# A change to a kernel

A Trainium2 kernel in raw Bass. Each change is traced through the code before it is run; then its result is given, and at the end why.

## The inputs

The reference program's inputs, by name, type and shape:

~~~text
x: float32 [4, 512, 512]
fside_BxSx1_0: float32 [4, 512, 1]
cond_2048: float32 [4, 512]
L1_cond_ada_w: float32 [512, 3072]
L1_cond_ada_b: float32 [3072]
L1_cond_qkv_w: float32 [512, 6144]
L1_cond_qkv_b: float32 [6144]
L1_cond_out_w: float32 [2048, 512]
L1_cond_out_b: float32 [512]
L1_cond_ffn_w1: float32 [512, 2048]
L1_cond_ffn_b1: float32 [2048]
L1_cond_ffn_w2: float32 [2048, 512]
L1_cond_ffn_b2: float32 [512]
~~~

## The kernel

This version passes the check below. Parts that the changes do not touch are left out, as marked.

~~~python
from contextlib import ExitStack
import numpy as np
import concourse.bass as bass
from concourse import mybir
F32 = mybir.dt.float32
F32R = mybir.dt.float32r
I32 = mybir.dt.int32
U16 = mybir.dt.uint16
BF16 = mybir.dt.bfloat16
F16 = mybir.dt.float16
ALU = mybir.AluOpType
ACT = mybir.ActivationFunctionType
AX = mybir.AxisListType
P = 128
B, T, D = 4, 512, 512
H, DH = 16, 128
F = 2048
KTOP = 5120
EPS = 1e-6
SCALE = DH ** -0.5
C = D // P
NT = T // P
KC = F // P
HALF = 1024
QUAD = 4
NHALF = 48
NQKV = 24
NUNIT = 12
STEPS = 32
LEVEL = 16
NCOUNT = T * T // P // 2
EXACT = "counts up to 2048 are exact in float16"
FIRST_TOTAL = 5
HEAD_STEPS = H - FIRST_TOTAL
ROWS = (slice(0, T // 2), slice(T // 2, T))
Y_PIECES = C + 1
LNS = 3
BANKS = {"out": (7, 4, 5, 6, 7), "mlp_out": (6, 4, 5, 7), "mlp_in": (4, 5, 6, 7, 0, 1, 2)}
TURNS = len(BANKS["mlp_in"])
MLP_IN_BANK_FREE = [1 + max(f for f in range(KC) if BANKS["mlp_in"][f % TURNS] == bank) for bank in BANKS["mlp_out"]]
TOP_BIT = float(1 << (LEVEL - 1))
BIG = float(1 << (LEVEL + 1))
FIRST_V, FIRST_S = 992, 1056
SHORT = P * FIRST_S // 2 - KTOP + 0.5
CONSTS = 6
COLS = {}
_at = 0
for _name, _n in (("bq", H), ("bk", H), ("bv", H), ("ob", C), ("b1", KC), ("b2", C),
                  ("ada_b", 6 * C), ("s", B * NT), ("cond", C * B)):
    COLS[_name] = (_at, _at + _n)
    _at += _n
NCOLS = _at
def bisection_slots():
    places = [("out", u, r) for u in range(1, 4) for r in range(4)][2:-4]
    places += [("mlp_in", u, r) for u in range(4) for r in range(4) if (u or r == 3) and (u < 3 or r)]
    places += [("mlp_out", u, r) for u in range(4) for r in range(4)]
    del places[LEVEL - HEAD_STEPS]
    return {place: HEAD_STEPS + n for n, place in enumerate(places[:STEPS - HEAD_STEPS])}
SLOTS = bisection_slots()
RANK_SLOT = ("mlp_out", 1, 1)
LN1_SLOT = ("mlp_out", 3, 2)
ADA_STEP = 8
FAR = float(1 << 20)
def places():
    place = {}
    for q in range(QUAD):
        for j in range(2):
            place[v_half(q, j)] = (0, j)
    for h in range(H):
        place[qk_half(h)] = (1, h % 2)
    for unit in range(NUNIT):
        for j in range(2):
            place[unit_half(unit, j)] = (unit % 2, j)
    return place
def v_half(q, j):
    return j if q == 0 else 4 + 6 * (q - 1) + j
def qk_half(h):
    if h < 2:
        return 2 + h
    if h < 14:
        return 4 + 6 * ((h - 2) // 4) + 2 + (h - 2) % 4
    return 24 + h - 14
def unit_half(unit, j):
    return 22 + j if unit == 0 else NQKV + 2 * unit + j
PLACE = places()
PLACES = [(region, half) for region in range(2) for half in range(2)]
def turns():
    turn, uses = {}, dict.fromkeys(PLACES, 0)
    for n in range(NHALF):
        turn[n] = uses[PLACE[n]]
        uses[PLACE[n]] += 1
    return turn, uses
TURN, USES = turns()
PRE = tuple([v_half(1, 0), v_half(1, 1)] + [unit_half(u, j) for u in (6, 7, 8) for j in range(2)])
EARLY = 4
ORDER = [n for n in range(EARLY)] + list(PRE) + [n for n in range(EARLY, NHALF) if n not in PRE]
AT = {n: k for k, n in enumerate(ORDER)}
AHEAD = EARLY + len(PRE)
DESKS = 3
def before_in_place(n, among):
    return sum(m in among for m in range(n) if PLACE[m] == PLACE[n])
GELU_LAG, LOW_LAG = 2, 3
def mlp_place(n):
    return ("mlp_in", n // 4, n % 4) if n < KC else ("mlp_out", 0, n - KC)
def is_t0(t):
    return isinstance(t, int) and t == 0
def count_split(t):
    return FIRST_V if is_t0(t) else NCOUNT
def is_first(b):
    return isinstance(b, int) and b == 0
def block_kernel(nc, x, cond, weights, ada_w, cols, out):
    ctx = ExitStack()
    with ctx:
        here = [(nc.sbuf_base + 31) // 32 * 32]
        def at(name, shape, dt, offset):
            return nc.alloc_sbuf_tensor_at(name, shape, dt, offset=offset)
        def room(nbytes):
            offset = here[0]
            here[0] += (nbytes + 31) // 32 * 32
            assert here[0] <= nc.sbuf_usable_end, here[0]
            return offset
        def new(name, shape, dt):
            n = 4 if dt in (F32, F32R, I32) else 2
            for s in shape[1:]:
                n *= s
            return at(name, shape, dt, room(n))
# ... lines 127 to 134 left out
        qk = new("qk", [P, 2, 2, T], F32R)
        act_at = room(2 * KC * T * 4)
        act = at("act", [P, 2, KC, T], F32R, act_at)
        adaw = at("adaw", [P, C, 6 * D], F32, act_at)
        prob_at = room(NT * T * 4)
# ... lines 140 to 160 left out
        before = new("before", [P, P], F16)
# ... lines 162 to 191 left out
        def col(name, i):
            return small[:, COLS[name][0] + i:COLS[name][0] + i + 1]
        scratch = nc.dram_tensor("split_weights", (NHALF, P, 2, HALF), F32, kind="Internal").ap()
        bank = [ctx.enter_context(nc.psum_tensor(f"bank{i}", [P, 512], F32)) for i in range(8)]
        def total(step):
            return bank[6 if step < HEAD_STEPS else 3]
        def sem(name):
            return ctx.enter_context(nc.semaphore(name))
# ... lines 200 to 217 left out
        y2_done, y2_gated, y2_back, out_ready = (sem("y2_done"), sem("y2_gated"), sem("y2_back"),
                                                 sem("out_ready"))
# ... lines 220 to 230 left out
        STORE_CREDIT = 16
# ... lines 232 to 235 left out
        def seq(view, b):
            return view[b] if isinstance(b, int) else view[bass.ds(b, 1)].rearrange("a p n -> (a p) n")
        def wait_apart(eng, signal, value):
            eng.wait_ge(signal, value)
            eng.sem_inc(waits_met, 1)
        desk_saved = [sem(f"desk_saved{i}") for i in range(DESKS)]
        def desk(k):
            turn = (k - EARLY) % DESKS
            if turn == 2:
                return qk[:, :, :, :].rearrange("p a s t -> p (a s t)").rearrange("p (s n) -> p s n", s=2)
            at = turn * 2 * HALF
            return xT[:, :, :, :].rearrange("p a c t -> p (a c t)")[:, at:at + 2 * HALF]\
                .rearrange("p (s n) -> p s n", s=2)
        def w_credit(place):
            return USES[place] - sum(PLACE[n] == place for n in PRE)
        def w_place(n):
            region, half = PLACE[n]
            return w[:, region, :, half * HALF:(half + 1) * HALF].bitcast(F32)
        def w_wait(eng, b, n):
            if is_first(b) and n in PRE:
                eng.wait_ge(w_in[PLACE[n]], 16 * (w_credit(PLACE[n]) + before_in_place(n, PRE) + 1))
            elif is_first(b):
                eng.wait_ge(w_ready, AT[n] + 1)
            else:
                eng.wait_ge(w_in[PLACE[n]], b * (16 * USES[PLACE[n]]) + 16 * (TURN[n] + 1))
        @block.sync
        def _(sp):
            def save_split(k):
                n = ORDER[k]
                sp.wait_ge(w_ready, k + 1)
                if n in PRE:
                    sp.dma_start(scratch[n], desk(k).bitcast(F32)).then_inc(desk_saved[(k - EARLY) % DESKS], 16)
                else:
                    sp.dma_start(scratch[n], w_place(n)).then_inc(w_saved[PLACE[n]], 16)
            def load_raw(lo, hi):
                for k in range(lo, hi):
                    if k >= 2:
                        sp.wait_ge(w_ready, k - 1)
                    sp.dma_start(wraw[:, k % 2, :], weights[ORDER[k]]).then_inc(raw_in[k % 2], 16)
                    if k >= 2:
                        save_split(k - 2)
            def load_ahead(n, freed, count):
                wait_apart(sp, freed, count)
                sp.wait_ge(w_saved[PLACE[n]], 16 * before_in_place(n, ORDER[:EARLY] + ORDER[AHEAD:]))
                sp.dma_start(w_place(n), scratch[n]).then_inc(w_in[PLACE[n]], 16)
            def load_split(b, n, freed, count):
                wait_apart(sp, freed, count)
                sp.dma_start(w_place(n), scratch[n]).then_inc(w_in[PLACE[n]], 16)
            def load_v(b, q):
                for j in range(2):
                    if q:
                        load_split(b, v_half(q, j), v_done, b * H + QUAD * q)
                    else:
                        load_split(b, v_half(q, j), y2_done, b * C + (Y2_CREDIT - 1))
            def load_qk(b, h):
                if h >= 2:
                    load_split(b, qk_half(h), k_done, b * H + (h - 1))
                else:
                    load_split(b, qk_half(h), y2_done, b * C + Y2_CREDIT)
            def load_unit_half(b, u, half):
# ... lines 296 to 304 left out
                elif u < 10:
                    load_split(b, n, f_done, b * KC + 4 * (u - 5))
                else:
                    load_split(b, n, y2_done, b * C + (Y2_CREDIT + u - 9))
            def load_unit(b, u):
                for half in range(2):
                    load_unit_half(b, u, half)
            def load_x(b):
                sp.dma_start(rank, seq(x_seq, b)).then_inc(xn_in, 16)
                row = cond[b:b + 1, :] if isinstance(b, int) else cond[bass.ds(b, 1), :]
                sp.dma_start(tb[:, :], row.to_broadcast([P, T])).then_inc(tb_in, 16)
            def load_x_again(b):
                sp.dma_start(xr[:, :, :].rearrange("p i d -> p (i d)"), seq(x_seq, b)).then_inc(xr_in, 16)
            def store(b):
                wait_apart(sp, out_ready, b + 1)
                sp.dma_start(seq(out_seq, b), x2[:, :, :].rearrange("p i d -> p (i d)"))\
                    .then_inc(out_stored, 16)
            def store_last(signal, columns):
                wait_apart(sp, signal, B)
                sp.dma_start(out[B - 1].rearrange("(p i) d -> p i d", p=P)[:, :, columns], x2[:, :, columns])\
                    .then_inc(out_stored, 16)
# ... lines 326 to 389 left out
        def _(pool):
# ... lines 391 to 396 left out
            nc.gpsimd.memset(offset[:, :], float(SHORT // P))
            pool.drain()
            nc.gpsimd.memset(offset[0:1, :], SHORT - SHORT // P * (P - 1)).then_inc(consts_ready, 1)
            pool.wait_ge(ident_zero, 2)
# ... lines 401 to 404 left out
            def clear_diagonal(t, *tiles):
                for i in tiles:
                    wait_apart(pool, adj_ready, t * NT + i + 1)
                    nc.gpsimd.affine_select(out=adj[:, i, :], in_=adj[:, i, :], compare_op=ALU.not_equal,
                                            fill=minus_inf, base=-i, pattern=[[1, T]],
                                            channel_multiplier=-NT).then_inc(diag_done, 1)
            def split_lo(k):
                region, half = PLACE[ORDER[k]]
                span = slice(half * HALF, (half + 1) * HALF)
                pool.wait_ge(w_hi, k + 1)
                nc.gpsimd.tensor_tensor(w[:, region, 1, span], wraw[:, k % 2, :],
                                        w[:, region, 0, span].bitcast(F32), ALU.subtract)\
                    .then_inc(w_ready, 1)
            def split_early(k):
                region, half = PLACE[ORDER[k]]
                pool.wait_ge(raw_in[k % 2], 16 * (k // 2 + 1))
                nc.gpsimd.tensor_copy(w[:, region, 0, half * HALF:(half + 1) * HALF], wraw[:, k % 2, :])\
                    .then_inc(w_hi, 1)
                split_lo(k)
            def split_on_desk(k):
                turn = (k - EARLY) // DESKS
                if turn:
                    pool.wait_ge(desk_saved[(k - EARLY) % DESKS], 16 * turn)
                pool.wait_ge(raw_in[k % 2], 16 * (k // 2 + 1))
                nc.gpsimd.tensor_copy(desk(k)[:, 0, :], wraw[:, k % 2, :]).then_inc(w_hi, 1)
                pool.wait_ge(w_hi, k + 1)
                nc.gpsimd.tensor_tensor(desk(k)[:, 1, :], wraw[:, k % 2, :], desk(k)[:, 0, :].bitcast(F32),
                                        ALU.subtract).then_inc(w_ready, 1)
            def finish_modulation():
                ada_b = small[:, COLS["ada_b"][0]:COLS["ada_b"][1]]
                pool.wait_ge(ada_raw, 1)
                nc.gpsimd.tensor_tensor(ada[:, :, :], ada[:, :, :],
                                        ada_b.unsqueeze(2).to_broadcast([P, 6 * C, B]), ALU.add)
                pool.drain()
                for part in (1, 4):
                    nc.gpsimd.tensor_scalar(ada[:, part * C:(part + 1) * C, :], ada[:, part * C:(part + 1) * C, :],
                                            1.0, None, ALU.add)
                pool.drain()
                nc.gpsimd.tensor_copy(ada1[:, :], ada[:, 0:2 * C, 0]).then_inc(ada_ready, 1)
            def first_sequence():
                for k in range(AHEAD, NHALF):
                    if ORDER[k] == qk_half(4):
                        clear_diagonal(1, 0, 1)
                    if ORDER[k] == qk_half(5):
                        clear_diagonal(1, 2, 3)
                    split_lo(k)
# ... lines 451 to 461 left out
        def _(act_e):
            def topk_exp(t):
                for i in range(NT):
                    act_e.wait_ge(xmax_ready, t * NT + (i + 1))
                    nc.scalar.activation(adj[:, i, :], adj[:, i, :], ACT.Exp, bias=nxmax[:, i:i + 1],
                                         accum_out=nxsum[:, i:i + 1]).then_inc(xexp_done, 1)
            def topk_count(t, step):
                at = count_split(t)
                src = keys16[:, at:, 1] if step < LEVEL else low[:, at:]
                act_e.wait_ge(cand_ready, t * (STEPS + 1) + (step + 1))
                with nc.allow_low_precision(reason=EXACT):
                    nc.scalar.activation(passed_s[:, :2 * NCOUNT - at], src, ACT.Sign, bias=cand[:, :], scale=-1.0,
                                         accum_out=cnt_s[:, :]).then_inc(counted_s, 1)
            def topk_sides(t):
                act_e.wait_ge(cand_ready, t * (STEPS + 1) + STEPS + 1)
                with nc.allow_low_precision(reason=EXACT):
                    nc.scalar.activation(signs[:, :], low[:, :], ACT.Sign, bias=cand[:, :], scale=-1.0,
                                         accum_out=sign_sum[:, :]).then_inc(signs_summed, 1)
                nc.scalar.mul(far_cand[:, :], cand[:, :], -FAR).then_inc(far_ready, 1)
                act_e.wait_ge(far_ready, t * 2 + 1)
                act_e.wait_ge(ties_counted, t + 1)
                nc.scalar.activation(low[:, :], low[:, :], ACT.Identity, bias=far_cand[:, :], scale=FAR)\
                    .then_inc(far_ready, 1)
            def ln_root(k, lo=0, hi=NT):
                act_e.wait_ge(var_ready, k + 1)
                nc.scalar.activation(std[:, lo:hi], var[:, lo:hi], ACT.Sqrt).then_inc(std_ready, 1)
            def ln_hi(k, shift, scale1, rows=slice(0, T)):
                for c in range(C):
                    act_e.wait_ge(zt_done, k * C + (c + 1))
                    nc.scalar.activation(xT[:, 0, c, rows], bank[c][:, rows], ACT.Identity,
                                         bias=shift[:, c:c + 1], scale=scale1[:, c:c + 1]).then_inc(xt_hi, 1)
                    nc.scalar.activation(tmp[:, c, rows], bank[c][:, rows], ACT.Identity,
                                         bias=shift[:, c:c + 1], scale=scale1[:, c:c + 1]).then_inc(xt_full, 1)
            def split_hi(b, n, freed, count):
                if not is_first(b) or AT[n] < AHEAD:
                    return
                region, half = PLACE[n]
                act_e.wait_ge(freed, count)
                k = AT[n]
                if TURN[n]:
                    act_e.wait_ge(w_saved[PLACE[n]], 16 * before_in_place(n, ORDER[:EARLY] + ORDER[AHEAD:]))
                act_e.wait_ge(raw_in[k % 2], 16 * (k // 2 + 1))
                nc.scalar.copy(w[:, region, 0, half * HALF:(half + 1) * HALF], wraw[:, k % 2, :])\
                    .then_inc(w_hi, 1)
            def split_v(b, q, *halves_of_it):
                for j in halves_of_it or (0, 1):
                    if q:
                        split_hi(b, v_half(q, j), v_done, b * H + QUAD * q)
                    else:
                        split_hi(b, v_half(q, j), y2_done, b * C + (Y2_CREDIT - 1))
            def split_qk(b, h):
                if h >= 2:
                    split_hi(b, qk_half(h), k_done, b * H + (h - 1))
                else:
                    split_hi(b, qk_half(h), y2_done, b * C + Y2_CREDIT)
            def split_unit(b, u, *halves_of_it):
                for half in halves_of_it or (0, 1):
# ... lines 519 to 525 left out
                    elif u < 10:
                        split_hi(b, n, f_done, b * KC + 4 * (u - 5))
                    else:
                        split_hi(b, n, y2_done, b * C + (Y2_CREDIT + u - 9))
            def v_part(b, idx):
                act_e.wait_ge(v_done, b * H + (idx + 1))
                if idx == QUAD:
                    act_e.wait_ge(out_stored, b * 16 + STORE_CREDIT)
                bk = bank[4 + idx] if idx < 4 else bank[7]
                nc.scalar.copy(v[:, (idx // 4) % 2, 0, idx % 4, :], bk[:, :]).then_inc(v_hi, 1)
            def qk_part(b, h):
                act_e.wait_ge(q_done, b * H + (h + 1))
                nc.scalar.activation(qk[:, 0, 0, :], bank[4 if h else 1][:, :], ACT.Identity,
                                     bias=col("bq", h))\
                    .then_inc(q_hi, 1)
                act_e.wait_ge(k_done, b * H + (h + 1))
                nc.scalar.activation(qk[:, 1, 0, :], bank[5 if h else 2][:, :], ACT.Identity,
                                     bias=col("bk", h))\
                    .then_inc(k_hi, 1)
# ... lines 545 to 571 left out
            def refill(b, h, half):
                if h in (3, 7):
                    split_v(b, h // QUAD + 2, half)
                elif h == 11:
                    split_unit(b, 0, half)
            def sequence(b, last=False):
# ... lines 578 to 587 left out
                def next_count(place):
                    step = SLOTS.get(place)
                    if not last and step is not None:
                        if step + 1 < STEPS:
                            topk_count(b + 1, step + 1)
                        else:
                            topk_sides(b + 1)
# ... lines 595 to 608 left out
                split_unit(b, 5, 1)
                for n in range(KC + GELU_LAG):
                    next_count(mlp_place(n))
                    f = n - GELU_LAG
                    if f < 0:
                        continue
                    act_e.wait_ge(f_done, b * KC + (f + 1))
                    if f >= 4:
                        act_e.wait_ge(h_lo, b * KC + (f - 3))
                    bk = bank[BANKS["mlp_in"][f % TURNS]]
                    nc.scalar.activation(tmp[:, f % 4, :], bk[:, :], ACT.Gelu,
# ... lines 620 to 661 left out
        def _(dve):
            V = nc.vector
            def count(t, step):
                end = count_split(t)
                src = keys16[:, :end, 1] if step < LEVEL else low[:, :end]
                with nc.allow_low_precision(reason=EXACT):
                    V.tensor_scalar(passed_v[:, :end], src, cand[:, :], None, op0=ALU.is_ge, op1=ALU.add,
                                    accum_out=cnt_v[:, :]).then_inc(counted_v, 1)
                if is_t0(t):
                    far = TOP_BIT / (1 << step % LEVEL) / 2
                    V.tensor_scalar(bounds[:, 0:1], cand[:, :], -far, None, ALU.add)
                    V.tensor_scalar(bounds[:, 1:2], cand[:, :], far, None, ALU.add)
                    dve.drain()
            def start_level(t, step):
                V.memset(cand[:, :], TOP_BIT - 0.5).then_inc(cand_ready, 1)
                dve.drain()
                count(t, step)
            def topk_rowmax(t):
                if t:
                    dve.wait_ge(xn_in, t * 16)
                for i in range(NT):
                    if not t:
                        dve.wait_ge(x0_in[i], 16)
                    V.tensor_reduce(nxmax[:, i:i + 1], adj[:, i, :], AX.X, ALU.max, negate=True)\
                        .then_inc(xmax_ready, 1)
                dve.wait_ge(small_in, 16)
                src = small[:, COLS["s"][0]:COLS["s"][1]].rearrange("p (b i) -> p b i", b=B)
                V.tensor_scalar(scur[:, :], src[:, t, :], float(np.float32(T ** -0.5)), None, ALU.mult)
            def topk_adj(t, lo, hi):
                dve.wait_ge(xexp_done, t * NT + hi)
                V.reciprocal(rinv[:, lo:hi], nxsum[:, lo:hi])
                dve.drain()
                V.tensor_tensor(factor[:, lo:hi], rinv[:, lo:hi], scur[:, lo:hi], ALU.mult)
                dve.drain()
                dve.wait_ge(tb_in, t * 16 + 16)
                for i in range(lo, hi):
                    V.scalar_tensor_tensor(adj[:, i, :], tb[:, :], factor[:, i:i + 1], adj[:, i, :],
                                           ALU.mult, ALU.mult).then_inc(adj_ready, 1)
                dve.drain()
            def topk_keys(t, lo, hi):
                for i in range(lo, hi):
                    dve.wait_ge(diag_done, t * NT + i + 1)
                    part = keys[:, i * T:(i + 1) * T]
                    V.tensor_scalar(flip, part, 31, -(1 << 31), ALU.arith_shift_right, ALU.bitwise_or)
                    dve.drain()
                    V.tensor_tensor(part, part, flip, ALU.bitwise_xor)
                    dve.drain()
            def topk_step(t, step):
                topk_move(t, step)
                if step % LEVEL != LEVEL - 1:
                    count(t, step + 1)
            def topk_move(t, step):
                dve.wait_ge(total_ready, t * STEPS + (step + 1))
                bit = TOP_BIT / (1 << step % LEVEL)
                if is_t0(t):
                    move = V.tensor_scalar(cand[:, :], total(step)[:, 0:1], bounds[:, 0:1], bounds[:, 1:2],
                                           ALU.max, ALU.min)
                else:
                    V.tensor_scalar(step_up[:, :], total(step)[:, 0:1], float(KTOP - P * NCOUNT // 2) - 0.5, bit,
                                    ALU.is_gt, ALU.mult)
                    dve.drain()
                    move = V.tensor_scalar(cand[:, :], cand[:, :], step_up[:, :], -bit / 2, ALU.add, ALU.add)
                if step != LEVEL - 1:
                    move.then_inc(cand_ready, 1)
                dve.drain()
                if step == LEVEL - 1:
                    V.tensor_scalar(low[:, :], keys16[:, :, 1], cand[:, :], float(1 << 17),
                                    ALU.subtract, ALU.mult)
                    dve.drain()
                    V.tensor_tensor(low[:, :], low[:, :], keys16[:, :, 0], ALU.add)
                    dve.drain()
                    start_level(t, step + 1)
                elif step == STEPS - 1:
                    with nc.allow_low_precision(reason=EXACT):
                        V.tensor_scalar(eqm[:, :], low[:, :], cand[:, :], None, op0=ALU.is_equal, op1=ALU.add,
                                        accum_out=n_eq[:, :]).then_inc(ties_counted, 1)
                    dve.drain()
            def topk_mask(t):
                V.tensor_tensor_scan(rank, eqm[:, :], eqm[:, :], 0.0, ALU.add, ALU.max)
                dve.wait_ge(ranks_ready, t + 1)
                V.tensor_scalar(need[:, :], bank[3][:, 0:1], -1.0, float(KTOP - P * NT * T // 2), ALU.mult, ALU.add)
                dve.drain()
                dve.wait_ge(far_ready, t * 2 + 2)
                dve.wait_ge(xr_in, t * 16 + 16)
                V.scalar_tensor_tensor(eqm[:, :], rank, need[:, :], low[:, :], ALU.subtract, ALU.is_le)
                dve.drain()
                V.tensor_tensor(xm[:, :, :].rearrange("p i d -> p (i d)"),
                                xr[:, :, :].rearrange("p i d -> p (i d)"), eqm[:, :], ALU.add)\
                    .then_inc(xm_ready, 1)
                dve.drain()
            def row_stats(src, part, lo, hi, tiles=range(NT)):
                for i in tiles:
                    V.bn_stats(stats[:, i, part, :], src[:, i, lo:hi])
            def normalise(k, src, parts, lo=0, hi=NT):
                dve.drain()
                for i in range(lo, hi):
                    V.bn_aggr(meanvar[:, i, :], stats[:, i, 0:parts, :].rearrange("p a s -> p (a s)"))
                dve.drain()
                V.tensor_scalar(var[:, lo:hi], meanvar[:, lo:hi, 1], EPS, None, ALU.add).then_inc(var_ready, 1)
                dve.wait_ge(std_ready, k + 1)
                V.reciprocal(rstd[:, lo:hi], std[:, lo:hi])
                dve.drain()
                V.tensor_tensor(newt[:, lo:hi], rstd[:, lo:hi], rstd[:, lo:hi], ALU.mult)
                dve.drain()
                V.scalar_tensor_tensor(newt[:, lo:hi], newt[:, lo:hi], -0.5, var[:, lo:hi], ALU.mult, ALU.mult)
                dve.drain()
                V.scalar_tensor_tensor(rstd[:, lo:hi], newt[:, lo:hi], 1.5, rstd[:, lo:hi], ALU.add, ALU.mult)
                dve.drain()
                for i in range(lo, hi):
                    V.tensor_scalar(z[:, i, :], src[:, i, :], meanvar[:, i, 0:1], rstd[:, i:i + 1],
                                    ALU.subtract, ALU.mult).then_inc(z_ready, 1)
            def modulate_lo(k, rows=slice(0, T)):
                for c in range(C):
                    dve.wait_ge(xt_full, k * C + (c + 1))
                    dve.wait_ge(xt_hi, k * C + (c + 1))
                    V.tensor_tensor(xT[:, 1, c, rows], tmp[:, c, rows], xT[:, 0, c, rows].bitcast(F32),
                                    ALU.subtract).then_inc(xt_lo, 1)
            def v_part(b, idx):
                dve.wait_ge(v_hi, b * H + (idx + 1))
                bk = bank[4 + idx] if idx < 4 else bank[7]
                V.tensor_tensor(v[:, (idx // 4) % 2, 1, idx % 4, :], bk[:, :],
                                v[:, (idx // 4) % 2, 0, idx % 4, :].bitcast(F32), ALU.subtract).then_inc(v_lo, 1)
            def biased_lo(dst, src, bias, hi):
                return V.scalar_tensor_tensor(dst, src, bias, hi.bitcast(F32), ALU.add, ALU.subtract)
            def qk_part(b, h):
                dve.wait_ge(q_hi, b * H + (h + 1))
                biased_lo(qk[:, 0, 1, :], bank[4 if h else 1][:, :], col("bq", h), qk[:, 0, 0, :]).then_inc(q_lo, 1)
                dve.wait_ge(k_hi, b * H + (h + 1))
                biased_lo(qk[:, 1, 1, :], bank[5 if h else 2][:, :], col("bk", h), qk[:, 1, 0, :]).then_inc(k_lo, 1)
            def topk_under_head(t, h):
                if h == 0:
                    topk_rowmax(t)
                elif h == 1:
                    topk_adj(t, 0, 2)
                elif h == 2:
                    topk_adj(t, 2, NT)
                    topk_keys(t, 0, 1)
                elif h == 3:
                    topk_keys(t, 1, 3)
                elif h == 4:
                    topk_keys(t, 3, NT)
                    start_level(t, 0)
                elif h >= FIRST_TOTAL:
                    count(t, h + 1 - FIRST_TOTAL)
            def head(b, h, last):
                tile = h * NT
                for i in range(NT + 1):
                    if i < NT:
                        dve.wait_ge(scores, b * (H * NT) + (tile + i + 1))
                        V.reduce_max(rowmax[:, i:i + 1], bank[i][:, :], AX.X)
                    if i:
                        dve.wait_ge(exp_done, b * (H * NT) + (tile + i))
                        V.reciprocal(rinv[:, i - 1:i], rowsum[:, i - 1:i])
                    dve.drain()
                    if i < NT:
                        V.tensor_scalar(nbias[:, i:i + 1], rowmax[:, i:i + 1], -SCALE, None, ALU.mult)\
                            .then_inc(nbias_ready, 1)
                    if i:
                        V.tensor_scalar(prob[:, i - 1, :], prob[:, i - 1, :], rinv[:, i - 1:i], None, ALU.mult)\
                            .then_inc(prob_ready, 1)
                if FIRST_TOTAL <= h and not last:
                    topk_move(b + 1, h - FIRST_TOTAL)
                if h + 1 < H:
                    qk_part(b, h + 1)
                for j in range(NT):
                    dve.wait_ge(pt_hi, b * (H * NT) + (tile + j + 1))
                    V.tensor_tensor(probT[:, 1, j, :], bank[j][:, :], probT[:, 0, j, :].bitcast(F32),
                                    ALU.subtract).then_inc(pt_lo, 1)
                if not last:
                    topk_under_head(b + 1, h)
                if h + QUAD < H:
                    v_part(b, h + QUAD)
                dve.wait_ge(o_hi, b * H + (h + 1))
                biased_lo(act[:, 1, h, :], bank[6][:, :], col("bv", h), act[:, 0, h, :]).then_inc(o_lo, 1)
            def gate(gated, u, bias, gates, bk, rows=slice(0, T)):
                V.tensor_scalar(yT[:, u, rows], bk[:, rows], col(bias, u), gates[:, u:u + 1],
                                ALU.add, ALU.mult).then_inc(gated, 1)
            def hidden_lo(b, f):
                dve.wait_ge(h_hi, b * KC + (f + 1))
                V.tensor_tensor(act[:, 1, f, :], tmp[:, f % 4, :], act[:, 0, f, :].bitcast(F32),
                                ALU.subtract).then_inc(h_lo, 1)
            def sequence(b, last=False):
                src = ada[:, 2 * C:6 * C, b] if isinstance(b, int) else \
                    ada[:, 2 * C:6 * C, bass.ds(b, 1)].rearrange("p c a -> p (c a)")
                V.tensor_copy(ada2[:, :], src)
                for idx in range(3):
                    v_part(b, idx)
                qk_part(b, 0)
                v_part(b, 3)
                for h in range(H):
                    head(b, h, last)
                def step_at(place):
                    if not last and place in SLOTS:
                        topk_step(b + 1, SLOTS[place])
                def attn_gate(u, half=0):
                    dve.wait_ge(y_done, b * Y_PIECES + (u + 1 + half))
                    gate(y_gated, u, "ob", ada2[:, 0:C], bank[BANKS["out"][u + half]],
                         ROWS[half] if u == C - 1 else slice(0, T))
                def mlp_gate(u):
                    dve.wait_ge(y2_done, b * C + (u + 1 + Y2_CREDIT))
                    gate(y2_gated, u, "b2", ada2[:, 3 * C:4 * C], bank[BANKS["mlp_out"][u]])
                def add_back(u, base, lo=0, hi=NT):
                    part = slice(u * P, (u + 1) * P)
                    return V.tensor_tensor(x2[:, lo:hi, part], base[:, lo:hi, part],
                                           bank[u][:, lo * P:hi * P].rearrange("p (i j) -> p i j", i=hi - lo),
                                           ALU.add)
                def attn_add(u, half=0):
                    dve.wait_ge(y_back, b * Y_PIECES + (u + 1 + half))
                    if u < C - 1:
                        return add_back(u, xm)
                    return add_back(u, xm, half * NT // 2, (half + 1) * NT // 2)
                def add_masked(i):
                    V.tensor_tensor(x2[:, i, :], x2[:, i, :], xm[:, i, :], ALU.add)
                def mlp_add(u):
                    dve.wait_ge(y2_back, b * C + (u + 1))
                    return add_back(u, x2)
                step_at(("out", 1, 2))
                attn_gate(0)
                step_at(("out", 1, 3))
                attn_gate(1)
                for r in range(4):
                    step_at(("out", 2, r))
                    if r in (1, 2):
                        attn_add(r - 1)
                attn_gate(2)
                attn_gate(3, 0)
                attn_add(2)
                attn_add(3, 0)
                dve.drain()
                row_stats(x2, 0, 0, D, range(0, NT // 2))
                normalise(b * LNS + 1, x2, 1, 0, NT // 2)
                attn_gate(3, 1)
                attn_add(3, 1).then_inc(y_added, 1)
                dve.drain()
                row_stats(x2, 0, 0, D, range(NT // 2, NT))
                modulate_lo(b * LNS + 1, ROWS[0])
                normalise(b * LNS + 2, x2, 1, NT // 2, NT)
                modulate_lo(b * LNS + 2, ROWS[1])
                for n in range(KC + LOW_LAG):
                    step_at(mlp_place(n))
                    if n >= KC:
                        add_masked(n - KC)
                    if n >= LOW_LAG:
                        hidden_lo(b, n - LOW_LAG)
                for u in range(4):
                    for r in range(4):
                        if u and r == 0:
                            mlp_gate(u - 1)
                        if 4 * u + r >= LOW_LAG:
                            step_at(("mlp_out", u, r))
                        if LOW_LAG <= 4 * u + r < NT:
                            add_masked(r)
                        if (u, r) == (1, 2):
                            mlp_add(0)
                        if u == 3 and r == 0:
                            mlp_add(1)
                            mlp_add(2).then_inc(y2_added, 1)
                        if not last and ("mlp_out", u, r) == RANK_SLOT:
                            next_modulation(b + 1)
                            topk_mask(b + 1)
                            row_stats(xm, 0, 0, D)
                            normalise(b * LNS + LNS, xm, 1)
                if not last:
                    modulate_lo(b * LNS + LNS)
                mlp_gate(3)
                mlp_add(3).then_inc(out_ready, 1)
            def next_modulation(t):
                src = ada[:, 0:2 * C, t] if isinstance(t, int) else \
                    ada[:, 0:2 * C, bass.ds(t, 1)].rearrange("p c a -> p (c a)")
                V.tensor_copy(ada1[:, :], src)
            topk_rowmax(0)
            topk_adj(0, 0, 2)
            topk_adj(0, 2, NT)
            topk_keys(0, 0, NT)
            start_level(0, 0)
            for step in range(STEPS):
                topk_step(0, step)
            topk_mask(0)
            row_stats(xm, 0, 0, D)
            normalise(0, xm, 1)
            modulate_lo(0)
            V.memset(newt[:, :], 0.0).then_inc(o_lo, 1)
            dve.wait_ge(ada_ready, 1)
            sequence(0)
            for b in range(1, B - 1):
                sequence(b)
            sequence(B - 1, last=True)
        @block.tensor
        def _(pe):
            def mm3(dst, w_hi_ap, w_lo_ap, x_hi_ap, x_lo_ap, first, last):
                pe.matmul(dst, w_hi_ap, x_hi_ap, start=first, stop=False)
                pe.matmul(dst, w_hi_ap, x_lo_ap, start=False, stop=False)
                return pe.matmul(dst, w_lo_ap, x_hi_ap, start=False, stop=last)
            def take_total(t, step):
                if is_t0(t) and step:
                    pe.wait_ge(cand_ready, step + 1)
                weight_v, weight_s = (big, minus_half_big) if is_t0(t) else (ones, minus_half)
                if is_t0(t):
                    pe.matmul(total(step)[:, 0:1], big[:, :], offset[:, :], start=True, stop=False)
                pe.wait_ge(counted_v, t * STEPS + (step + 1))
                pe.wait_ge(counted_s, t * STEPS + (step + 1))
                pe.matmul(total(step)[:, 0:1], weight_v[:, :], cnt_v[:, :], start=not is_t0(t), stop=False)
                pe.matmul(total(step)[:, 0:1], weight_s[:, :], cnt_s[:, :], start=False, stop=True)\
                    .then_inc(total_ready, 1)
            def take_ranks(t):
                pe.wait_ge(ties_counted, t + 1)
                pe.wait_ge(signs_summed, t + 1)
                pe.matmul(bank[3][:, 0:1], minus_half[:, :], n_eq[:, :], start=True, stop=False)
                pe.matmul(bank[3][:, 0:1], before[:, :], n_eq[:, :], start=False, stop=False)
                pe.matmul(bank[3][:, 0:1], minus_half[:, :], sign_sum[:, :], start=False, stop=True)\
                    .then_inc(ranks_ready, 1)
            def transpose_z(k, tiles=range(NT), chunks=range(C)):
                for i in tiles:
                    pe.wait_ge(z_ready, k * NT + (i + 1))
                    for c in chunks:
                        ins = pe.transpose(bank[c][:, i * P:(i + 1) * P], z[:, i, c * P:(c + 1) * P], ident[:, :])
                        if i == tiles[-1]:
                            ins.then_inc(zt_done, 1)
            def v_mm(bk, m, c):
                part, rows = slice(c * T, (c + 1) * T), slice(m * P, (m + 1) * P)
                return mm3(bk[:, :], xT[:, 0, c, rows], xT[:, 1, c, rows], w[:, 0, 0, part], w[:, 0, 1, part],
                           c == 0, c == C - 1)
            def first_v_tiles(b):
                for c in range(C):
                    if c % 2 == 0:
                        w_wait(pe, b, v_half(0, c // 2))
                    part = slice(c * T, (c + 1) * T)
                    pe.wait_ge(xt_hi, b * (LNS * C) + (c + 1))
                    for m in range(NT - 1):
                        x_hi = xT[:, 0, c, m * P:(m + 1) * P]
                        pe.matmul(bank[4 + m][:, :], x_hi, w[:, 0, 0, part], start=c == 0, stop=False)
                        pe.matmul(bank[4 + m][:, :], x_hi, w[:, 0, 1, part], start=False, stop=False)
                    pe.wait_ge(xt_lo, b * (LNS * C) + (c + 1))
                    for m in range(NT - 1):
                        ins = pe.matmul(bank[4 + m][:, :], xT[:, 1, c, m * P:(m + 1) * P], w[:, 0, 0, part],
                                        start=False, stop=c == C - 1)
                        if c == C - 1:
                            ins.then_inc(v_done, 1)
            def v_tile(b, idx):
                q, m = idx // 4, idx % 4
                if idx >= QUAD:
                    pe.wait_ge(v_lo, b * H + idx)
                for c in range(C):
                    if m == 0 and c % 2 == 0:
                        w_wait(pe, b, v_half(q, c // 2))
                    ins = v_mm(bank[7], m, c)
                ins.then_inc(v_done, 1)
            def qk_proj(b, h):
                w_wait(pe, b, qk_half(h))
                for which, done in ((0, q_done), (1, k_done)):
                    bk = bank[(4 if h else 1) + which]
                    if h == 1:
                        pe.wait_ge(v_lo, b * H + (which + 1))
                    for c in range(C):
                        part = slice((h % 2) * HALF + c * 2 * P + which * P, (h % 2) * HALF + c * 2 * P + which * P + P)
                        ins = mm3(bk[:, :], w[:, 1, 0, part], w[:, 1, 1, part], xT[:, 0, c, :], xT[:, 1, c, :],
                                  c == 0, c == C - 1)
                    ins.then_inc(done, 1)
            def head(b, h, last):
                pe.wait_ge(q_lo, b * H + (h + 1))
                pe.wait_ge(k_lo, b * H + (h + 1))
                for i in range(NT):
                    rows = slice(i * P, (i + 1) * P)
                    mm3(bank[i][:, :], qk[:, 0, 0, rows], qk[:, 0, 1, rows], qk[:, 1, 0, :], qk[:, 1, 1, :],
                        True, True).then_inc(scores, 1)
                step = h - FIRST_TOTAL
                if 0 <= step < HEAD_STEPS and not last:
                    pe.wait_ge(o_lo, b * H + (h + 1))
                    take_total(b + 1, step)
                if h + 1 < H:
                    qk_proj(b, h + 1)
                if h == H - 1:
                    wide(b, "out", 0, 9, KC - 1, y_done)
                    wide(b, "out", 1, 0, 6, y_done)
                pe.wait_ge(prob_ready, b * (H * NT) + (h * NT + NT))
                for j in range(NT):
                    for i in range(NT):
                        ins = pe.transpose(bank[j][:, i * P:(i + 1) * P], prob[:, i, j * P:(j + 1) * P], ident[:, :])
                    ins.then_inc(pt_done, 1)
                if h + QUAD < H:
                    v_tile(b, h + QUAD)
                elif h < H - 1:
                    wide(b, "out", 0, 3 * (h + QUAD - H), 3 * (h + QUAD - H) + 3, y_done)
                else:
                    wide(b, "out", 1, 6, 8, y_done)
                q, m = h // QUAD, h % QUAD
                if m == 0:
                    pe.wait_ge(v_lo, b * H + 4 * (q + 1))
                pe.wait_ge(o_lo, b * H + (h + 1))
                if 0 <= step < HEAD_STEPS and not last:
                    pe.wait_ge(cand_ready, (b + 1) * (STEPS + 1) + (step + 2))
                for j in range(NT):
                    pe.wait_ge(pt_lo, b * (H * NT) + (h * NT + j + 1))
                    part = slice(m * P, (m + 1) * P)
                    ins = mm3(bank[6][:, :], v[:, q % 2, 0, j, part], v[:, q % 2, 1, j, part],
                              probT[:, 0, j, :], probT[:, 1, j, :], j == 0, j == NT - 1)
                ins.then_inc(pv_done, 1)
            def transpose_back(b, u, gated, back, tiles=range(NT), half=0):
                per = Y_PIECES if gated is y_gated else C
                pe.wait_ge(gated, b * per + (u + 1 + half))
                for i in tiles:
                    ins = pe.transpose(bank[u][:, i * P:(i + 1) * P], yT[:, u, i * P:(i + 1) * P], ident[:, :])
                ins.then_inc(back, 1)
            def wide(b, phase, u, lo, hi, done, rows=slice(0, T), half=0):
                unit = (0 if phase == "out" else 8) + u
                for kc in range(lo, hi):
                    if kc % 8 == 0:
                        w_wait(pe, b, unit_half(unit, kc // 8))
                    if phase == "out" and kc >= KC - 2:
                        pe.wait_ge(o_lo, b * H + (kc + 2))
                    if phase == "mlp_out" and kc == 0:
                        pe.wait_ge(h_hi, b * KC + MLP_IN_BANK_FREE[u])
                    if phase == "mlp_out" and u == 0 and (kc % 4 == 0 or kc == KC - 1):
                        pe.wait_ge(h_lo, b * KC + (KC if kc == KC - 1 else min(kc + 4, KC - 1)))
                    part = slice(kc * P, (kc + 1) * P)
                    ins = mm3(bank[BANKS[phase][u + half]][:, rows], w[:, unit % 2, 0, part], w[:, unit % 2, 1, part],
                              act[:, 0, kc, rows], act[:, 1, kc, rows], kc == 0, kc == KC - 1)
                    if kc == KC - 1:
                        ins.then_inc(done, 1)
            def between(b, place, last):
                if last:
                    return
                if place in SLOTS:
                    take_total(b + 1, SLOTS[place])
                if place == RANK_SLOT:
                    take_ranks(b + 1)
                if place == LN1_SLOT:
                    pe.wait_ge(y2_added, b + 1)
                    transpose_z(b * 2 + 2)
            def mlp_in(b, last):
                def mm_hi(f, c, rows):
                    part = slice(c * T + f * P, c * T + (f + 1) * P)
                    pe.matmul(bank[4 + f][:, rows], w[:, 0, 0, part], xT[:, 0, c, rows], start=c == 0, stop=False)
                    pe.matmul(bank[4 + f][:, rows], w[:, 0, 1, part], xT[:, 0, c, rows], start=False, stop=False)
                def mm_lo(f, c, rows):
                    part = slice(c * T + f * P, c * T + (f + 1) * P)
                    return pe.matmul(bank[4 + f][:, rows], w[:, 0, 0, part], xT[:, 1, c, rows], start=False,
                                     stop=c == C - 1)
                def mm(f, c, rows=slice(0, T)):
                    unit = 4 + f // 4
                    part = slice(c * T + (f % 4) * P, c * T + (f % 4 + 1) * P)
                    return mm3(bank[BANKS["mlp_in"][f % TURNS]][:, rows], w[:, unit % 2, 0, part], w[:, unit % 2, 1, part],
                               xT[:, 0, c, rows], xT[:, 1, c, rows], c == 0, c == C - 1)
                for half in range(2):
                    if half:
                        transpose_z(b * 2 + 1, range(NT // 2, NT))
                    for c in range(C):
                        if c % 2 == 0:
                            w_wait(pe, b, unit_half(4, c // 2))
                        pe.wait_ge(xt_hi, b * (LNS * C) + ((half + 1) * C + c + 1))
                        for f in range(4):
                            mm_hi(f, c, ROWS[half])
# ... lines 1114 to 1118 left out
                between(b, ("mlp_in", 0, 3), last)
                for f in range(4, KC):
                    if f >= TURNS:
                        pe.wait_ge(h_hi, b * KC + (f - TURNS + 1))
                    for c in range(C):
                        if f % 4 == 0 and c % 2 == 0:
# ... lines 1125 to 1128 left out
            def sequence(b, first=False, last=False):
# ... lines 1130 to 1138 left out
                wide(b, "out", 1, 8, 10, y_done)
                wide(b, "out", 0, KC - 1, KC, y_done)
                between(b, ("out", 1, 2), last)
                wide(b, "out", 1, 10, KC, y_done)
                between(b, ("out", 1, 3), last)
                for r in range(4):
# ... lines 1145 to 1147 left out
                    between(b, ("out", 2, r), last)
                wide(b, "out", 3, 0, KC, y_done, ROWS[0])
                transpose_back(b, 2, y_gated, y_back)
                wide(b, "out", 3, 0, 2, y_done, ROWS[1], 1)
                transpose_back(b, 3, y_gated, y_back, range(0, NT // 2))
                wide(b, "out", 3, 2, KC, y_done, ROWS[1], 1)
                transpose_z(b * 2 + 1, range(0, NT // 2), range(0, C - 1))
                transpose_back(b, 3, y_gated, y_back, range(NT // 2, NT), 1)
# ... lines 1156 to 1169 left out
            def finish_earlier(b):
                transpose_back(b - 1, 3, y2_gated, y2_back)
# ... lines 1172 to 1195 left out
def _half_units(qkv_w, out_w, w1, w2):
    n = H * DH
    q = qkv_w.reshape(C, P, 3 * n)
    def pack(a):
        return a.transpose(1, 0, 2).reshape(P, -1)
# ... lines 1201 to 1207 left out
    for u in range(4):
        units = (pack(out_w.reshape(KC, P, D)[:, :, u * P:(u + 1) * P]),
                 pack(w1.reshape(C, P, F)[:, :, u * T:(u + 1) * T]),
                 pack(w2.reshape(KC, P, D)[:, :, u * P:(u + 1) * P]))
        for layer, one in enumerate(units):
            for j in range(2):
                halves[unit_half(4 * layer + u, j)] = one[:, j * HALF:(j + 1) * HALF]
    return halves
def kernel(x, fside_BxSx1_0, cond_2048, L1_cond_ada_w, L1_cond_ada_b, L1_cond_qkv_w, L1_cond_qkv_b,
# ... lines 1217 to 1223 left out
    def columns(a):
        return a.reshape(-1, P).T
# ... lines 1226 to 1233 left out
    args = [nc.dram_tensor(name, a.shape, mybir.dt.from_np(a.dtype), kind="ExternalInput").ap()
            for name, a in arrays.items()]
    out = nc.dram_tensor("out", (B, T, D), F32, kind="ExternalOutput").ap()
# ... lines 1237 to 1239 left out
~~~

## The check

Each version is built for the chip and then run in the instruction-level simulator with its race detector on. The run must end, and the outputs must be finite and agree with the reference within bounds. A version can fail by a data race, a semaphore race, a deadlock, NaN or inf, wrong values, a read of memory that it has not written, or a refusal by the build. The simulator fills memory that was never written with NaN and refuses most reads of bytes that still belong to an earlier tile. The race detector takes semaphore waits and drains, with what follows from them, as order. Queue order serves between TensorE's matmuls and transposes, except in the row-tile case below; on another engine it does not order a compute instruction's write after an earlier compute instruction's read, whatever the distance. It also counts as data races, when nothing orders them, two engines on one PSUM bank and 32-partition quadrant, reads included; two matmuls from different row tiles of one tiling mode into one bank and quadrant; and two Pool instructions in which different Q7 cores both read or both write the same 16 partitions, the cores being counted from each operand's start partition. A wait on an engine's compute instruction covers its earlier compute instructions. Most reads of SBUF or PSUM bytes last written under another tensor's name are refused, padding included.

## Change 1, to the kernel above

~~~diff
--- before.py
+++ after.py
@@ -899,8 +899,6 @@
                 modulate_lo(b * LNS + 2, ROWS[1])
                 for n in range(KC + LOW_LAG):
                     step_at(mlp_place(n))
-                    if n >= KC:
-                        add_masked(n - KC)
                     if n >= LOW_LAG:
                         hidden_lo(b, n - LOW_LAG)
                 for u in range(4):
@@ -909,8 +907,9 @@
                             mlp_gate(u - 1)
                         if 4 * u + r >= LOW_LAG:
                             step_at(("mlp_out", u, r))
-                        if LOW_LAG <= 4 * u + r < NT:
-                            add_masked(r)
+                        if (u, r) in ((0, 3), (1, 0)):
+                            add_masked(2 * u)
+                            add_masked(2 * u + 1)
                         if (u, r) == (1, 2):
                             mlp_add(0)
                         if u == 3 and r == 0:
~~~

### Trace

1. The diff, hunk by hunk.
   - Hunk 1 (DVE `sequence`, mlp_in loop, n = 0..18): removes `add_masked(n - KC)` at n = 16, 17, 18. These updated `x2[:, i, :]` from `xm[:, i, :]` for i = 0, 1, 2.
   - Hunk 2 (mlp_out loop): removes `add_masked(r)`, which fired only at (0, 3) for i = 3. It adds tiles 0 and 1 at (u, r) = (0, 3), and tiles 2 and 3 at (1, 0). No semaphore, bank or shape changes.

2. Coverage. At (0, 3), `add_masked(2 * u)` gives 0 and `2 * u + 1` gives 1. At (1, 0) the same expressions give 2 and 3. Each of the four tiles is added once, as before. All four are issued before `mlp_add(0)` at (1, 2), so the intended sum is unchanged.

3. Do the removed calls take waits with them? `add_masked` is one `V.tensor_tensor` with no `wait_ge` and no `then_inc`. No counter shifts and no waiter loses an increment, so deadlock does not arise from this change.

4. Are the later calls still ahead of the rewrite of `xm`? For a non-last b, RANK_SLOT is ("mlp_out", 1, 1), after (1, 0). `topk_mask` runs two `dve.drain()` calls before its `tensor_tensor` into `xm`. The reads of `xm` by tiles 2 and 3 are complete by then. Closed by those drains.

5. Are the new writes of `x2` ordered after earlier reads of it? `normalise` reads `x2` into `z` with `z_ready`. The mlp_in path runs through PE transposes (`zt_done`), ScalarE (`xt_full`, `xt_hi`) and the waits in `modulate_lo`. `modulate_lo(b * LNS + 2, ROWS[1])` closes this before the mlp_in loop begins. Moving the adds later only increases that margin.

6. Tiles 0 and 1 against `mlp_add(0)`. At (1, 0), `mlp_gate(0)` is issued first and increments `y2_gated`. PE's `transpose_back` waits for that gate and increments `y2_back`. `mlp_add(0)` waits `y2_back >= b*C + 1`. A wait on an engine's compute instruction covers its earlier compute instructions, so everything before `mlp_gate(0)` is ordered, including tiles 0 and 1 at (0, 3). Closed by `dve.wait_ge(y2_back, b * C + (u + 1))`.

7. Tiles 2 and 3 against `mlp_add(0)`. Within (1, 0) the order is `mlp_gate(0)`, `step_at`, `add_masked(2)`, `add_masked(3)`. These two come after the gate, so the `y2_back` chain does not reach them. What else could order them?
   - Middle trip, b = 1: at (1, 1), `next_modulation(2)` and `topk_mask(2)` run, with drains, then `normalise` with more. These precede (1, 2), so this trip is ordered. The same holds for b = 0 and b = 2.
   - Last trip, b = 3 with `last=True`: `step_at` returns without issuing because of `if not last and place in SLOTS`. The RANK_SLOT block is also skipped by `if not last`. The DVE stream is then: `mlp_gate(0)` with `y2_gated` to 13, the add of x2 tile 2, the add of x2 tile 3, wait `y2_back >= 13`, and `mlp_add(0)`.

8. Could the `y2_back` wait cover those adds through another path? Neither add increments anything, and no later DVE instruction increments before `mlp_add(0)`. The PE sequence is partly left out. Even so, PE cannot wait on an unsignalled instruction, and a later DVE signal would sit behind `mlp_add(0)` itself. No drain stands between.

9. Bytes. `add_masked(2)` and `add_masked(3)` write `x2[:, 2, 0:512]` and `x2[:, 3, 0:512]`. `mlp_add(0)` is `add_back(0, x2)`, which reads and writes `x2[:, 0:4, 0:128]`. Columns 0 to 127 of tiles 2 and 3 overlap as a read after a write and as a write after a write. The Trainium skill's Vector engine page says that the pipeline flush after an op does not make a same-engine read after a write safe without a semaphore. Queue order on VectorE therefore does not close it.

10. The former placement in that last trip: tile 3 was added at (0, 3), before `mlp_gate(0)`, and was covered by the `y2_back` chain of step 6. The change takes two tiles out of that cover. `mlp_add(1)` and `mlp_add(2)` come after `mlp_gate(1)` and `mlp_gate(2)`, whose signals do cover the adds, so only `mlp_add(0)` is exposed.

11. Weighing. Capacity, operand legality and PSUM use are unchanged, and batches 0 to 2 are ordered by drains. The last batch leaves an unordered read after write on `x2` on every schedule. The forecast is a data race reported on `x2` between `add_masked(2)` or `add_masked(3)` and `mlp_add(0)` in `sequence(B - 1, last=True)`.

Verdict before the run: it fails with a data race (chance of passing: 4 in 100).

### Result

The version failed with a data race.

~~~text
RaceCondition: Single-core race (core 0)
READ(x2_66) without proper synchronization with prior op WRITE(x2_66) which is DVE instruction #2428, but this READ is only synchronized with DVE instructions through #2427.
Prior Instruction I-8058 : DVE TensorTensor out=[dt.float32@x2_66_set+1024:[[2048, 128], [1, 512]]] in=[dt.float32@x2_66_set+1024:[[2048, 128], [1, 512]], dt.float32@xm_49_set+1024:[[2048, 128], [1, 512]]] op=AluOpType.add 
Current Instruction I-8061 : DVE TensorTensor wait:S[y2_back]>=13 out=[dt.float32@x2_66_set:[[2048, 128], [512, 4], [1, 128]]] in=[dt.float32@x2_66_set:[[2048, 128], [512, 4], [1, 128]], dt.float32@bank0_set:[[512, 128], [1, 512]]] op=AluOpType.add 
~~~

## Trying a fix

Steps 7 and 9 found this fault. Prior I-8058, DVE #2428, writes x2_66_set+1024, which is `add_masked(2)`; current I-8061 is `mlp_add(0)`, whose y2_back>=13 covers DVE only through #2427. The repair must order both late adds before that read.

~~~diff
--- before.py
+++ after.py
@@ -912,4 +912,5 @@
                             add_masked(2 * u + 1)
                         if (u, r) == (1, 2):
+                            dve.drain()
                             mlp_add(0)
                         if u == 3 and r == 0:
~~~

The drain stands after `add_masked(2)` and `add_masked(3)` on every trip, so both writes finish before `mlp_add(0)` reads or writes `x2`. It waits only for earlier DVE work, already free to finish, so it adds no deadlock and moves no semaphore count. The failing run had reached the last trip, which speaks for the earlier ones. The remaining risk is a later reader of `x2` in left-out lines; `y2_added` and `out_ready` still follow all four `add_masked` adds. Chance of passing: 96 in 100.

The patched version passed the check.

The run confirms that the drain before `mlp_add(0)` satisfies the check; the patched version was not run on a chip. The patch cures the fault and keeps the new placement of all four adds. On trips 0 to 2 it adds more order than needed, since the drains at RANK_SLOT already stand there. Placing the adds of (1, 0) before `mlp_gate(0)` is another place to mend.

## Why change 1 failed

The rule that decides the case comes from the stated check: a wait covers the signalled instruction and the earlier ones, and DVE queue order does not order this read. Before the change, all four adds were issued before `mlp_gate(0)`, so its signal covered them.

Harm on a chip is unclear. The Trainium skill's Vector engine page calls a same-engine read after write unsafe, yet reports that one intervening DVE op removed the stale read. Here the add of tile 3 stands between tile 2's add and `mlp_add(0)`, and the last columns of tile 3 are not read by `mlp_add(0)`.

The trace in hindsight. The forecast was right. Steps 7 and 9 decided it and hold: the first finds nothing but the gate's chain before `mlp_add(0)` in the last batch, and the second finds the overlap in columns 0 to 127. Steps 6 and 8 lean on PE calls that are partly left out; the limit that the message reports settles that doubt for tile 2. That drains order batches 0 to 2 follows from the printed code. The failing run is consistent with it, since it stopped only at the last batch, and the patched version puts a further drain in every batch, so its pass does not test it separately.

To carry over. When VectorE writes are moved past an instruction whose semaphore signal used to cover them, check each later overlapping read or write for a wait or drain that still does. Do so separately for the last iteration, where skipped blocks take their drains with them.
